# A change to a kernel

A Trainium2 kernel in raw Bass. Each change is traced through the code before it is run; then its result is given, and at the end why.

## The inputs

From the reference program:

~~~python
kernel_name = 'mk_perceiver_d2_seqx_r2_5f44da'
~~~

The reference program's inputs, by name, type and shape:

~~~text
x: float32 [1, 256, 512]
ctx_1024: float32 [1, 25088, 512]
L0_xattn_W: float32 [512, 1024]
L0_xattn_b: float32 [512]
L0_attn_Wqkv: float32 [1536, 512]
L0_attn_bqkv: float32 [1536]
L0_attn_Wo: float32 [512, 512]
L0_attn_bo: float32 [512]
L0_ffn_gate_w: float32 [16, 512]
L0_ffn_gate_bias: float32 [16]
L0_ffn_w1: float32 [16, 384, 512]
L0_ffn_w2: float32 [16, 512, 384]
L0_ffn_w3: float32 [16, 384, 512]
L0_ffn_ws1: float32 [384, 512]
L0_ffn_ws2: float32 [512, 384]
L0_ffn_ws3: float32 [384, 512]
L1_xattn_Wq: float32 [512, 512]
L1_xattn_bq: float32 [512]
L1_xattn_Wk: float32 [512, 512]
L1_xattn_bk: float32 [512]
L1_xattn_Wv: float32 [512, 512]
L1_xattn_bv: float32 [512]
L1_xattn_Wo: float32 [512, 512]
L1_xattn_bo: float32 [512]
L1_attn_w_qkv: float32 [512, 1536]
L1_attn_b_qkv: float32 [1536]
L1_attn_w_o: float32 [512, 512]
L1_attn_b_o: float32 [512]
L1_ffn_gate_w: float32 [512, 8]
L1_ffn_gate_b: float32 [8]
L1_ffn_w1: float32 [8, 512, 2048]
L1_ffn_b1: float32 [8, 2048]
L1_ffn_w2: float32 [8, 2048, 512]
L1_ffn_b2: float32 [8, 512]
L1_ffn_ln_g: float32 [512]
L1_ffn_ln_b: float32 [512]
~~~

## The kernel

This version passes the check below. Parts that the changes do not touch are left out, as marked.

~~~python
from contextlib import ExitStack
import numpy as np
import concourse.bass as bass
from concourse import mybir
P = 128
F32 = mybir.dt.float32
F32R = mybir.dt.float32r
ALU = mybir.AluOpType
ACT = mybir.ActivationFunctionType
AX = mybir.AxisListType
D = 512
NC = 4
NCTX = 25088
GT = 256
NG = NCTX // GT
NT = NCTX // P
NCH = 4 * NT
H = 16
SCALE = float(1.0 / np.sqrt(np.float32(32.0)))
NEG = -1.0e30
C_L0Q, C_L0K, C_L1XQ, C_L1XK, C_L1AQ, C_L1AK = 0, 4, 8, 12, 16, 20
R_L0X, R_L0V, R_L0O, R_XV, R_XO, R_AV, R_AO = range(7)
BSLOT = [0, 1, 2, 3, 0, 1, 2]
# ... lines 24 to 40 left out
    def matmul(self, *a, **k):
        return "matmul", a, k
    def transpose(self, *a, **k):
        return "transpose", a, k
    def activation(self, *a, **k):
        return "activation", a, k
    def tensor_tensor(self, *a, **k):
        return "tensor_tensor", a, k
    def tensor_scalar(self, *a, **k):
        return "tensor_scalar", a, k
    def scalar_tensor_tensor(self, *a, **k):
        return "scalar_tensor_tensor", a, k
    def tensor_reduce(self, *a, **k):
        return "tensor_reduce", a, k
    def tensor_copy(self, *a, **k):
        return "tensor_copy", a, k
    def reciprocal(self, *a, **k):
        return "reciprocal", a, k
    def memset(self, *a, **k):
        return "memset", a, k
# ... lines 61 to 66 left out
    def dma_start(self, *a, **k):
        return "dma_start", a, k
class Queues:
# ... lines 70 to 74 left out
    def op(self, eng, fn, *waits, inc=True):
        waits = [w for w in waits if w is not None]
        if self.chained and eng in ("act", "dve", "pool") and self.n[eng]:
            waits.append((eng, self.n[eng]))
        need = []
        for s, v in waits:
            if self.seen[eng].get(s, 0) < v:
                self.seen[eng][s] = v
                need.append((s, v))
        if inc:
            self.n[eng] += 1
        self.q[eng].append((need, fn(Noted()), eng if inc else None, 1))
        return (eng, self.n[eng])
    def dma(self, fn, sem, *waits):
        need = []
        for s, v in [w for w in waits if w is not None]:
            if self.seen["sp"].get(s, 0) < v:
                self.seen["sp"][s] = v
                need.append((s, v))
        self.n[sem] = self.n.get(sem, 0) + 16
        self.q["sp"].append((need, fn(Noted()), sem, 16))
        return (sem, self.n[sem])
    def play(self, eng, e, sems):
        for need, (name, args, kw), sem, by in self.q[eng]:
            for s, v in need:
                e.wait_ge(sems[s], v)
            ins = CALLS[name](e, args, kw)
            if sem is not None:
                ins.then_inc(sems[sem], by)
def build(nc, a):
    K = Queues()
# ... lines 106 to 119 stand in the diff
        BC = sb("BC", [P, 24])
        ident = sb("ident", [P, P])
        mask0 = sb("mask0", [P, 384])
        mask1 = sb("mask1", [P, 256])
        lt = sb("lt", [P, 256])
        st = sb("st", [P, 2, 6])
        mv = sb("mv", [P, 2, 2])
        rstd = sb("rstd", [P, 2])
# ... lines 128 to 135 stand in the diff
        m_x = dma(lambda e: e.dma_start(X[:, :, :], a["x"]), "d_x")
        m_wkv = dma(lambda e: e.dma_start(WA[:, 0:4096], a["wkv"]), "d_wa")
        m_bc = dma(lambda e: e.dma_start(BC[:, :], a["bcol"]), "d_bc")
        def load_bias(r, *w):
            s = BSLOT[r]
# ... lines 141 to 147 stand in the diff
                                             fill=1.0, base=0, pattern=[[-1, P]], channel_multiplier=1))
        op("pool", lambda e: e.memset(mask0[:, :], 0.0))
        op("pool", lambda e: e.affine_select(out=mask0[:, 0:128], in_=mask0[:, 0:128], compare_op=ALU.is_ge,
                                             fill=NEG, base=0, pattern=[[-1, P]], channel_multiplier=1))
        op("pool", lambda e: e.affine_select(out=mask0[:, 128:256], in_=mask0[:, 128:256], compare_op=ALU.is_ge,
                                             fill=NEG, base=-1, pattern=[[1, P]], channel_multiplier=-1))
        op("pool", lambda e: e.affine_select(out=mask0[:, 256:384], in_=mask0[:, 256:384], compare_op=ALU.is_ge,
                                             fill=NEG, base=0, pattern=[[-1, P]], channel_multiplier=1))
        op("pool", lambda e: e.memset(mask1[:, :], 0.0))
        for w in range(2):
            op("pool", lambda e, w=w: e.memset(mask1[0:64, 128 * w + 64:128 * w + 128], NEG))
            op("pool", lambda e, w=w: e.memset(mask1[64:128, 128 * w:128 * w + 64], NEG))
        op("pool", lambda e: e.memset(lt[:, :], 1.0))
        op("pool", lambda e: e.affine_select(out=lt[:, :].rearrange("p (a b) -> p a b", a=16),
# ... lines 162 to 168 stand in the diff
            m_wsplit = op("dve", lambda e, m=m: e.tensor_tensor(
                WKV[:, 2 * m + 1, :, :], wraw[:, m], WKV[:, 2 * m, :, :].bitcast(F32), ALU.subtract), m_wkv, hi)
        m_wl0 = dma(lambda e: e.dma_start(WA[:, :], a["l0a"]), "d_wa", m_wsplit)
        NP1 = NG // 2
        sums = small[:, 0:4 * NG]
        m_red = []
# ... lines 175 to 189 stand in the diff
            for i in range(2):
                op("dve", lambda e, i=i: e.bn_stats(st[:, i, :], X[:, i, :]), *w)
                m = op("dve", lambda e, i=i: e.bn_aggr(mv[:, i, :], st[:, i, :]))
            op("pool", lambda e: e.tensor_scalar(rstd[:, :], mv[:, :, 1], 1e-5, None, ALU.add), m)
            m = op("pool", lambda e: e.tensor_tensor(rstd[:, :], rstd[:, :], half[:, :], ALU.pow))
            for i in range(2):
                m = op("dve", lambda e, i=i: e.tensor_scalar(
                    XN[:, i, :], X[:, i, :], mv[:, i, 0:1], rstd[:, i:i + 1], ALU.subtract, ALU.mult), m)
            return m
        def transpose_to(dst, src, m_src, *w, roll=0, unroll=0):
            for c in range(NC):
# ... lines 201 to 204 left out
                if c % 2:
                    b = c // 2
                    d = dst[:, 2 * b:2 * b + 2, :]
                    s = bank(b).rearrange("p (c i) -> p c i", c=2)
                    if not roll:
                        out = op("act" if b else "dve", lambda e, d=d, s=s, b=b: (
                            e.activation(d, s, ACT.Copy) if b else e.tensor_copy(d, s)), m)
                    else:
                        op("dve", lambda e, d=d, s=s: e.tensor_copy(d[:, :, 0:256 - roll], s[:, :, roll:256]), m)
                        out = op("dve", lambda e, d=d, s=s: e.tensor_copy(d[:, :, 256 - roll:256], s[:, :, 0:roll]))
                    if not b:
                        first = out
# ... lines 217 to 228 stand in the diff
                                                      start=(c == 0), stop=False), *m_xt, m_l0x, inc=False)
            for c in range(NC):
                m = op("pe", lambda e, i=i, c=c: e.matmul(bank(2 + i), SBC[:, c, :], w0[:, 1, c, :],
# ... lines 232 to 248 stand in the diff
            su = small[:, 16:48].rearrange("p (h i) -> p h i", i=2)
            rc = small[:, 48:80].rearrange("p (h i) -> p h i", i=2)
            m = layernorm(XN, last("pe"))
            m_xt = transpose_to(XT, XN, m, roll=roll)
            for m8 in range(8):
                b = 2 + m8 // 2
                o = 256 * (m8 % 2)
                for c in range(NC):
                    m = op("pe", lambda e, m8=m8, c=c, b=b, o=o: e.matmul(
                        bank(b, o, 256), wq[:, c, 128 * m8:128 * m8 + 128], XT[:, c, :],
                        start=(c == 0), stop=(c == NC - 1)), *m_xt, m_w, inc=(c == NC - 1))
                if m8 % 2:
                    for z in (m8 - 1, m8):
                        oz = 256 * (z % 2)
                        if z < 4:
                            m_q = op("dve", lambda e, z=z, b=b, oz=oz: e.tensor_scalar(
                                QT[:, z, :], bank(b, oz, 256), BC[:, cq + z:cq + z + 1], SCALE, ALU.add, ALU.mult),
                                m, m_bc)
                        else:
                            m_q = op("dve", lambda e, z=z, b=b, oz=oz: e.tensor_scalar(
# ... lines 269 to 277 left out
            for i in range(2):
                m_xb = op("dve", lambda e, i=i: e.tensor_tensor(X[:, i, :], X[:, i, :], BI[:, BSLOT[ro], :], ALU.add),
# ... lines 280 to 282 left out
            m_ex = {}
# ... lines 284 to 328 left out
            m = op("dve", lambda e: e.reciprocal(rc, su), m_ex[3])
            for i in range(2):
                m = op("dve", lambda e, i=i: e.tensor_tensor(
                    AT[:, i, :].rearrange("p (h d) -> p h d", h=H), bank(6 + i).rearrange("p (h d) -> p h d", h=H),
                    rc[:, :, i].unsqueeze(2).to_broadcast([P, H, 32]), ALU.mult), m_pvs[15])
            m_at = transpose_to(ATT, AT, m, m_sm[3], roll=(256 - roll) % 256)
            for i in range(2):
                for c in range(NC):
                    m = op("pe", lambda e, i=i, c=c: e.matmul(
                        bank(2 + i), ATT[:, c, 128 * i:128 * i + 128], wo[:, c, :],
# ... lines 339 to 348 stand in the diff
            for x in range(n):
                vv = v[:, x * E:(x + 1) * E]
                o = vv.unsqueeze(1).to_broadcast([P, E, E])
                s = vv.unsqueeze(2).to_broadcast([P, E, E])
                l = lt[:, :].rearrange("p (a b) -> p a b", a=16)[:, 0:E, 0:E]
                op("dve", lambda e, x=x, o=o, s=s: e.tensor_tensor(g[:, x], o, s, ALU.is_equal))
                op("dve", lambda e, x=x, l=l: e.tensor_tensor(g[:, x], g[:, x], l, ALU.mult), m_const)
# ... lines 356 to 362 stand in the diff
        m_gw = dma(lambda e: e.dma_start(small[:, 0:80], a["l0g"]), "d_g", last("dve"), last("act"))
        m_xt = transpose_to(XT, XNF, m)
        comb = small[:, 80:112].rearrange("p (i n) -> p i n", i=2)
        sc, v, rk, t16 = small[:, 112:128], small[:, 128:144], small[:, 144:160], small[:, 160:176]
        gs, gm, t1 = small[:, 176:180], small[:, 180:184], small[:, 184:185]
        tmp = small[:, 768:1024]
        for i in range(2):
            for c in range(NC):
                m = op("pe", lambda e, i=i, c=c: e.matmul(bank(3, 16 * i, 16), XT[:, c, 128 * i:128 * i + 128],
                                                          gw[:, c, :], start=(c == 0), stop=(c == NC - 1)),
                       *m_xt, m_gw, inc=(c == NC - 1))
        m_gate = m
        for i in range(2):
# ... lines 376 to 383 left out
            gmb = gm.unsqueeze(2).to_broadcast([P, 4, 4])
            v4 = v.rearrange("p (g a) -> p g a", g=4)
            t4 = t16.rearrange("p (g a) -> p g a", g=4)
            op("dve", lambda e: e.tensor_tensor(v4, v4, gmb, ALU.mult))
            op("dve", lambda e: e.tensor_scalar(t4, gmb, -1.0, 1.0e30, ALU.add, ALU.mult))
            op("dve", lambda e: e.tensor_tensor(v, v, t16, ALU.add))
            ranks(rk, v, 16, tmp)
            op("dve", lambda e: e.tensor_scalar(t16, rk, 4.0, None, ALU.is_lt))
            op("dve", lambda e: e.tensor_tensor(t16, t16, sc, ALU.mult))
            op("dve", lambda e: e.tensor_reduce(t1, t16, axis=AX.X, op=ALU.add))
# ... lines 394 to 452 stand in the diff
        for g in range(3):
# ... lines 454 to 472 stand in the diff
        m_pro = last("dve")
        K.chained = False
        nm = small[:, 0:16].rearrange("p (b s) -> p b s", b=4)
        su = small[:, 16:32].rearrange("p (b s) -> p b s", b=4)
# ... lines 477 to 492 stand in the diff
                    n += 1
                    m = op("pe", lambda e, wh=wh, xh=xh, c=c, n=n: e.matmul(
                        bank(4, 0, GT), WKV[:, wh, c, 128 * ch:128 * ch + 128], CTX[:, b, xh, c, :],
                        start=(n == 1), stop=(n == 12)), m_lo[g], m_klo.get(m_kprev[0]), inc=(n == 12))
# ... lines 497 to 512 stand in the diff
                m = op("pe", lambda e, xh=xh, wh=wh, c=c, n=n: e.matmul(
                    bank(5), CTX[:, b, xh, c, j:j + 128], WKV[:, 2 + wh, c, :],
                    start=(n == 0), stop=(n == 11)), m_lo[g], m_vev.get(t - 1), inc=(n == 11))
            if half:
                m_vp[t] = m
        def evac_v(t):
            m_vev[t] = op("dve", lambda e: e.tensor_tensor(V[:, t % 2, :], bank(5), BI[:, BSLOT[R_XV], :], ALU.add),
                          m_vp[t], m_vs.get(4 * (t - 2) + 3), m_bi[R_XV])
        def scores(k):
            t, c = k // 4, k % 4
# ... lines 523 to 532 stand in the diff
            pb = 2 * (k % 2)
            m_mx[k] = op("dve", lambda e: e.tensor_reduce(
                nm[:, b, :].rearrange("p (a s) -> p a s", a=2),
                PB[:, pb:pb + 2, :].rearrange("p a (s i) -> p a s i", s=2), axis=AX.X, op=ALU.max, negate=True),
                m_s[k], m_ex.get(k - 4))
            for s in range(4):
                m = op("act", lambda e, s=s: e.activation(
                    EE[:, b, s, :], bank(pb + s // 2, 256 * (s % 2), 256), ACT.Exp, bias=nm[:, b, s:s + 1],
                    accum_out=su[:, b, s:s + 1]), m_mx[k], m_pv.get(k - 4), m_rc.get(k - 4), inc=(s == 3))
            m_ex[k] = m
        def scale_v(k):
            b, t, c = k % 4, k // 4, k % 4
            m_rc[k] = op("dve", lambda e: e.reciprocal(rc[:, b, :], su[:, b, :]), m_ex[k], m_vs.get(k - 4))
            m_vs[k] = op("pool", lambda e: e.tensor_tensor(
                VS[:, b, :].rearrange("p (s d) -> p s d", s=4),
                V[:, t % 2, 128 * c:128 * c + 128].rearrange("p (s d) -> p s d", s=4),
                rc[:, b, :].unsqueeze(2).to_broadcast([P, 4, 32]), ALU.mult), m_rc[k], m_pv.get(k - 4), m_vev[t])
        def mix(k):
            t, c, b = k // 4, k % 4, k % 4
            for s in range(4):
                m = op("pe", lambda e, s=s: e.matmul(
                    PB[32 * s:32 * s + 32, 6 + c // 2, 256 * (c % 2):256 * (c % 2) + 256],
                    VS[:, b, 32 * s:32 * s + 32], EE[:, b, s, :],
# ... lines 556 to 570 stand in the diff
            g, tt = t // 2, t % 2
            scores(k)
            softmax(k)
            if k >= 1:
# ... lines 575 to 593 stand in the diff
        mix(NCH - 2)
        mix(NCH - 1)
        K.chained = True
        m = m_pv[NCH - 1]
        for b in range(2):
            m2 = op("act" if b else "dve", lambda e, b=b: (
                e.activation(OT[:, 2 * b:2 * b + 2, :].rearrange("p c i -> p (c i)"), bank(6 + b), ACT.Copy) if b
                else e.tensor_copy(OT[:, 0:2, :].rearrange("p c i -> p (c i)"), bank(6))), m)
        m1 = last("dve")
        for i in range(2):
# ... lines 604 to 632 stand in the diff
            for c in range(NC):
                m = op("pe", lambda e, i=i, c=c: e.matmul(bank(3, 8 * i, 8), XT[:, c, 128 * i:128 * i + 128],
                                                          gw[:, c, :], start=(c == 0), stop=(c == NC - 1)),
                       *m_xt, m_b1, inc=(c == NC - 1))
        comb = small[:, 80:96].rearrange("p (i n) -> p i n", i=2)
        lg, rk, t8, mxv, sv = small[:, 112:120], small[:, 120:128], small[:, 128:136], small[:, 136:137], small[:, 137:138]
        m_gate = m
        for i in range(2):
            op("dve", lambda e, i=i: e.tensor_tensor(lg, bank(3, 8 * i, 8), gbb, ALU.add), m_gate, last("act"))
            op("dve", lambda e: e.tensor_scalar(lg, lg, 1.0 / 0.9, None, ALU.mult))
            ranks(rk, lg, 8, tmp[:, 0:64])
            m = op("dve", lambda e: e.tensor_reduce(mxv, lg, axis=AX.X, op=ALU.max, negate=True))
            m = op("act", lambda e: e.activation(t8, lg, ACT.Exp, bias=mxv), m)
            op("dve", lambda e: e.tensor_scalar(rk, rk, 2.0, None, ALU.is_lt))
            op("dve", lambda e: e.tensor_tensor(t8, t8, rk, ALU.mult), m)
# ... lines 648 to 696 stand in the diff
        down1(127)
        K.chained = True
        for i in range(2):
            op("dve", lambda e, i=i: e.bn_stats(st[:, i, :], ACC[:, i, :]))
            m = op("dve", lambda e, i=i: e.bn_aggr(mv[:, i, :], st[:, i, :]))
        op("pool", lambda e: e.tensor_scalar(rstd[:, :], mv[:, :, 1], 1e-5, None, ALU.add), m)
        m = op("pool", lambda e: e.tensor_tensor(rstd[:, :], rstd[:, :], half[:, :], ALU.pow))
        for i in range(2):
            op("dve", lambda e, i=i: e.tensor_scalar(
                ACC[:, i, :], ACC[:, i, :], mv[:, i, 0:1], rstd[:, i:i + 1], ALU.subtract, ALU.mult), m)
            op("dve", lambda e, i=i: e.tensor_tensor(ACC[:, i, :], ACC[:, i, :], lng, ALU.mult), m_ln)
            op("dve", lambda e, i=i: e.tensor_tensor(ACC[:, i, :], ACC[:, i, :], lnb, ALU.add))
            m2 = op("dve", lambda e, i=i: e.tensor_tensor(X[:, i, :], X[:, i, :], ACC[:, i, :], ALU.add))
        m_out = dma(lambda e: e.dma_start(a["out"], X[:, :, :]), "d_out", m2)
        sems = {}
        for s in K.n:
            if s != "sp":
                sems[s] = ctx.enter_context(nc.semaphore("s_" + s))
        block = ctx.enter_context(nc.Block())
        @block.sync
        def _(e):
# ... lines 718 to 720 left out
        def _(e):
            K.play("pe", e, sems)
        @block.scalar
        def _(e):
            K.play("act", e, sems)
        @block.vector
        def _(e):
            K.play("dve", e, sems)
        @block.gpsimd
        def _(e):
            K.play("pool", e, sems)
def layout(inp):
# ... lines 733 to 741 left out
    ctx = f["ctx_1024"].reshape(NG, GT, NC, P).transpose(0, 3, 2, 1).reshape(NG, P, NC * GT)
# ... lines 743 to 746 left out
    w1 = np.concatenate([f["L0_ffn_w1"], f["L0_ffn_ws1"][None]])
    w2 = np.concatenate([f["L0_ffn_w2"], f["L0_ffn_ws2"][None]])
    w3 = np.concatenate([f["L0_ffn_w3"], f["L0_ffn_ws3"][None]])
    l0f = np.stack([flat(rows(w1[e].T), rows(w3[e].T), rows(w2[e].T)) for e in range(17)])
    l1f = []
# ... lines 752 to 785 left out
~~~

## The check

Each version is built for the chip and then run in the instruction-level simulator with its race detector on. The run must end, and the outputs must be finite and agree with the reference within bounds. A version can fail by a data race, a semaphore race, a deadlock, NaN or inf, wrong values, a read of memory that it has not written, or a refusal by the build. The simulator fills memory that was never written with NaN and refuses most reads of bytes that still belong to an earlier tile.

## Change 1, to the kernel above

~~~diff
--- before.py
+++ after.py
@@ -106,14 +106,8 @@
     op, dma = K.op, K.dma
     ctx = ExitStack()
     with ctx:
-        def sb(name, shape, dt=F32):
-            return ctx.enter_context(nc.sbuf_tensor(name, shape, dt))
-        WKV = sb("WKV", [P, 4, NC, D], F32R)
-        CTX = sb("CTX", [P, 2, 2, NC, GT], F32R)
-        KHL = sb("KHL", [P, 2, 2, NC, GT], F32R)
-        QB = sb("QB", [P, 2, NC, 4, 256], F32R)
-        WB = sb("WB", [P, 13824])
-        WA = sb("WA", [P, 8192])
+        def sb(name, shape, dt=F32, over=None):
+            return (over or ctx).enter_context(nc.sbuf_tensor(name, shape, dt))
         X = sb("X", [P, 2, D])
         XT = sb("XT", [P, NC, 256])
         BI = sb("BI", [P, 4, D])
@@ -128,8 +122,11 @@
         half = sb("half", [P, 2])
         small = sb("small", [P, 1024])
         PB = ctx.enter_context(nc.psum_tensor("PB", [P, 8, 512], F32))
-        def wb(o, n):
-            return WB[:, o:o + n]
+        kv_life, life = ExitStack(), ExitStack()
+        WKV = sb("WKV", [P, 4, NC, D], F32R, kv_life)
+        WA = sb("WA", [P, 8192], over=life)
+        W0 = sb("W0", [P, 4096], over=life)
+        AR = sb("AR", [P, 10752], over=life)
         def bank(b, o=0, n=512):
             return PB[:, b, o:o + n]
         K.chained = True
@@ -141,7 +138,7 @@
             return dma(lambda e: e.dma_start(BI[:, s, :], a["brow"][r:r + 1, :].to_broadcast([P, D])),
                        f"d_bi{s}", *w)
         m_bi = {r: load_bias(r) for r in (R_L0X, R_L0V, R_L0O, R_XV)}
-        m_l0x = dma(lambda e: e.dma_start(wb(8192, 4096), a["l0x"]), "d_w0")
+        m_l0x = dma(lambda e: e.dma_start(W0[:, :], a["l0x"]), "d_w0")
         op("pool", lambda e: e.memset(half[:, :], -0.5))
         op("pool", lambda e: e.memset(ident[:, :], 0.0))
         op("pool", lambda e: e.affine_select(out=ident[:, :], in_=ident[:, :], compare_op=ALU.not_equal,
@@ -162,7 +159,7 @@
                                              in_=lt[:, :].rearrange("p (a b) -> p a b", a=16),
                                              compare_op=ALU.is_gt, fill=0.0, base=0,
                                              pattern=[[1, 16], [-1, 16]], channel_multiplier=0))
-        m_const = op("pool", lambda e: e.memset(QB[:, :, :, :, :].bitcast(F32), 0.0))
+        m_const = (op("pool", lambda e: e.memset(small[:, 1000:1024], 0.0)))
         wraw = WA[:, 0:4096].rearrange("p (m c n) -> p m c n", m=2, c=NC)
         for m in range(2):
             hi = op("act", lambda e, m=m: e.activation(WKV[:, 2 * m, :, :], wraw[:, m], ACT.Copy), m_wkv)
@@ -175,15 +172,15 @@
         for n in range(NP1):
             r = n % 4
             m = dma(lambda e, n=n, r=r: e.dma_start(
-                wb(2048 * r, 2048).rearrange("p (g f) -> p g f", g=2),
+                AR[:, 2048 * r:2048 * r + 2048].rearrange("p (g f) -> p g f", g=2),
                 a["ctx"][2 * n:2 * n + 2].rearrange("g p f -> p g f")), f"d_c{r}",
                 m_red[n - 4] if n >= 4 else None)
             m_red.append(op("dve", lambda e, n=n, r=r: e.tensor_reduce(
-                sums[:, 8 * n:8 * n + 8], wb(2048 * r, 2048).rearrange("p (g f) -> p g f", f=GT),
+                sums[:, 8 * n:8 * n + 8], AR[:, 2048 * r:2048 * r + 2048].rearrange("p (g f) -> p g f", f=GT),
                 axis=AX.X, op=ALU.add), m))
         csum = small[:, 400:404]
         op("dve", lambda e: e.tensor_reduce(csum, sums.rearrange("p (g c) -> p c g", c=NC), axis=AX.X, op=ALU.add))
-        SBC = wb(0, 512).rearrange("p (c i) -> p c i", c=NC)
+        SBC = AR[:, 0:512].rearrange("p (c i) -> p c i", c=NC)
         m_sbc = op("dve", lambda e: e.tensor_scalar(SBC, csum.unsqueeze(2).to_broadcast([P, NC, P]),
                                                     1.0 / NCTX, None, ALU.mult))
         def layernorm(XN, *w):
@@ -217,12 +214,12 @@
             return [first, out]
         def last(eng):
             return (eng, K.n[eng])
-        XN = wb(12288, 1024).rearrange("p (i n) -> p i n", i=2)
+        XN = AR[:, 9728:10752].rearrange("p (i n) -> p i n", i=2)
         m = layernorm(XN, m_x)
         m_xt = transpose_to(XT, XN, m)
         for i in range(2):
             m_xb = op("dve", lambda e, i=i: e.tensor_tensor(X[:, i, :], X[:, i, :], BI[:, 0, :], ALU.add), m_bi[R_L0X])
-        w0 = wb(8192, 4096).rearrange("p (m c n) -> p m c n", m=2, c=NC)
+        w0 = W0[:, :].rearrange("p (m c n) -> p m c n", m=2, c=NC)
         for i in range(2):
             for c in range(NC):
                 op("pe", lambda e, i=i, c=c: e.matmul(bank(2 + i), XT[:, c, 128 * i:128 * i + 128], w0[:, 0, c, :],
@@ -232,17 +229,17 @@
                                                           start=False, stop=(c == NC - 1)), m_sbc, inc=(c == NC - 1))
             m_xr = op("dve", lambda e, i=i: e.tensor_tensor(X[:, i, :], X[:, i, :], bank(2 + i), ALU.add), m)
         m_bi[R_XO] = load_bias(R_XO, m_xb)
-        def self_attention(cq, ck, rv, ro, m_w, mask, blocks, roll):
+        def self_attention(WA, AR, cq, ck, rv, ro, m_w, mask, blocks, roll):
             NB = len(blocks)
             W = 128 * NB
-            XN = wb(9728, 1024).rearrange("p (i n) -> p i n", i=2)
-            QT = wb(0, 1024).rearrange("p (c i) -> p c i", c=NC)
-            KT = wb(1024, 1024).rearrange("p (c i) -> p c i", c=NC)
-            V = wb(2048, 1024).rearrange("p (i n) -> p i n", i=2)
-            SM = wb(3072, 2 * 4 * W).rearrange("p (b s w) -> p b s w", b=2, s=4)
-            PT = wb(6144, 4 * W).rearrange("p (s w) -> p s w", s=4)
-            AT = wb(7680, 1024).rearrange("p (i n) -> p i n", i=2)
-            ATT = wb(8704, 1024).rearrange("p (c i) -> p c i", c=NC)
+            XN = AR[:, 9728:9728 + 1024].rearrange("p (i n) -> p i n", i=2)
+            QT = AR[:, 0:0 + 1024].rearrange("p (c i) -> p c i", c=NC)
+            KT = AR[:, 1024:1024 + 1024].rearrange("p (c i) -> p c i", c=NC)
+            V = AR[:, 2048:2048 + 1024].rearrange("p (i n) -> p i n", i=2)
+            SM = AR[:, 3072:3072 + 2 * 4 * W].rearrange("p (b s w) -> p b s w", b=2, s=4)
+            PT = AR[:, 6144:6144 + 4 * W].rearrange("p (s w) -> p s w", s=4)
+            AT = AR[:, 7680:7680 + 1024].rearrange("p (i n) -> p i n", i=2)
+            ATT = AR[:, 8704:8704 + 1024].rearrange("p (c i) -> p c i", c=NC)
             wq = WA[:, 0:6144].rearrange("p (c n) -> p c n", c=NC)
             wo = WA[:, 6144:8192].rearrange("p (c n) -> p c n", c=NC)
             nm = small[:, 0:8].rearrange("p (s i) -> p s i", i=2)
@@ -339,10 +336,10 @@
                         start=(c == 0), stop=(c == NC - 1)), *m_at, inc=(c == NC - 1))
                 op("dve", lambda e, i=i: e.tensor_tensor(X[:, i, :], X[:, i, :], bank(2 + i), ALU.add), m)
             return m_xb
-        m_xb = self_attention(C_L0Q, C_L0K, R_L0V, R_L0O, m_wl0, mask0, [(0, 0), (1, 0), (1, 1)], 0)
+        m_xb = self_attention(WA, AR, C_L0Q, C_L0K, R_L0V, R_L0O, m_wl0, mask0, [(0, 0), (1, 0), (1, 1)], 0)
         m_bi[R_AV] = load_bias(R_AV, m_xb)
         m_bi[R_AO] = load_bias(R_AO, m_xb)
-        m_wl1 = dma(lambda e: e.dma_start(WA[:, :], a["l1a"]), "d_wa", last("pe"))
+        life.close()
         def ranks(dst, v, E, tmp, n=1):
             g = tmp.rearrange("p (g a b) -> p g a b", g=n, a=E)
             t = small[:, 512:512 + n * E * E].rearrange("p (g a b) -> p g a b", g=n, a=E)
@@ -356,7 +353,13 @@
                 op("dve", lambda e, x=x, o=o, s=s: e.tensor_tensor(t[:, x], o, s, ALU.is_gt))
                 op("dve", lambda e, x=x: e.tensor_tensor(g[:, x], g[:, x], t[:, x], ALU.add))
                 op("dve", lambda e, x=x: e.tensor_reduce(dst[:, x * E:(x + 1) * E], g[:, x], axis=AX.X, op=ALU.add))
-        XNF = wb(12544, 1024).rearrange("p (i n) -> p i n", i=2)
+        life = ExitStack()
+        WF = sb("WF", [P, 2, 3, 1536], over=life)
+        WS = sb("WS", [P, 2, 3, 2, 1536], F32R, life)
+        XS = sb("XS", [P, 2, NC, 256], F32R, life)
+        HS = sb("HS", [P, 2, 3, 2, 256], F32R, life)
+        HF = sb("HF", [P, 2, 3, 256], over=life)
+        XNF = WF[:, 1, 0:2, :].rearrange("p m n -> p (m n)")[:, 0:1024].rearrange("p (i n) -> p i n", i=2)
         gw = small[:, 0:64].rearrange("p (c n) -> p c n", c=NC)
         m = layernorm(XNF, last("pe"))
         gb = small[:, 64:80]
@@ -394,59 +397,93 @@
             op("dve", lambda e: e.tensor_scalar(t1, t1, 1e-20, None, ALU.add))
             op("dve", lambda e: e.reciprocal(t1, t1))
             op("dve", lambda e, i=i: e.tensor_scalar(comb[:, i, :], t16, t1, 2.5, ALU.mult, ALU.mult))
-        ring = lambda r: wb(4608 * r, 4608).rearrange("p (m f) -> p m f", m=3)
-        hT = wb(10240, 1536).rearrange("p (r k i) -> p r k i", r=2, k=3)
-        sg = wb(11776, 768).rearrange("p (k i) -> p k i", k=3)
-        m_free, m_y, m_acc, m_h = {}, {}, {}, {}
+        split_xt = lambda XS: (
+            op("dve", lambda e: e.tensor_copy(XS[:, 0], XT[:, :, :]), *m_xt),
+            op("dve", lambda e: e.tensor_tensor(XS[:, 1], XT[:, :, :], XS[:, 0].bitcast(F32), ALU.subtract)))[1]
+        m_xs = split_xt(XS)
         m_start = [last("pe"), last("dve"), last("act")]
         K.chained = False
-        def up0(x):
+        m_hf, m_free, m_acc, m_h, m_w, m_sp, m_dn, m_up = ({} for _ in range(8))
+        def load0(x):
+            m_w[x] = dma(lambda e: e.dma_start(WF[:, x % 2].rearrange("p m f -> p (m f)"), a["l0f"][x]),
+                         f"d_f{x % 2}", m_sp.get((x - 2, 2)), *m_start)
+        def split0(x, m):
             r = x % 2
-            m_w = dma(lambda e, x=x, r=r: e.dma_start(wb(4608 * r, 4608), a["l0f"][x]), f"d_f{r}",
-                      m_free.get(x - 2), *m_start)
-            w1 = ring(r)[:, 0, :].rearrange("p (c n) -> p c n", c=NC)
-            w3 = ring(r)[:, 1, :].rearrange("p (c n) -> p c n", c=NC)
+            hi = op("act", lambda e: e.activation(WS[:, r, m, 0, :], WF[:, r, m, :], ACT.Copy), m_w[x],
+                    (m_up if m < 2 else m_dn).get(x - 2), *m_start)
+            m_sp[x, m] = op("dve", lambda e: e.tensor_tensor(
+                WS[:, r, m, 1, :], WF[:, r, m, :], WS[:, r, m, 0, :].bitcast(F32), ALU.subtract), hi)
+            if m == 2 and x + 2 < 17:
+                load0(x + 2)
+        def up0(x, k):
+            r, n = x % 2, 3 * x + k
+            for u in range(2):
+                q = 0
+                for wh, xh in ((0, 0), (0, 1), (1, 0)):
+                    w = WS[:, r, u, wh, :].rearrange("p (c n) -> p c n", c=NC)
+                    for c in range(NC):
+                        q += 1
+                        m = op("pe", lambda e, w=w, c=c, xh=xh, q=q, u=u: e.matmul(
+                            bank(k, 256 * u, 256), w[:, c, 128 * k:128 * k + 128], XS[:, xh, c, :],
+                            start=(q == 1), stop=(q == 12)), m_sp[x, u], m_hf.get(n - 3), m_xs, inc=(u == 1 and q == 12))
+            m_up[x] = m
+            ms = op("act", lambda e: e.activation(HF[:, 0, k, :], bank(k, 0, 256), ACT.Silu), m, m_hf.get(n - 3),
+                    *m_start)
+            m_hf[n] = op("dve", lambda e: e.tensor_tensor(
+                HF[:, 1, k, :], HF[:, 0, k, :], bank(k, 256, 256), ALU.mult), ms, m_h.get(n - 3))
+            hi = op("dve", lambda e: e.tensor_copy(HS[:, r, k, 0, :], HF[:, 1, k, :]), m_hf[n], m_dn.get(x - 2))
+            m_h[n] = op("pool", lambda e: e.tensor_tensor(
+                HS[:, r, k, 1, :], HF[:, 1, k, :], HS[:, r, k, 0, :].bitcast(F32), ALU.subtract), hi)
+        def down0(x, i):
+            r = x % 2
+            b = 4 + 2 * r + i
+            steps = [(hh, wh, k) for k in range(3) for hh, wh in ((0, 0), (0, 1), (1, 0))]
+            for q, (hh, wh, k) in enumerate(steps):
+                w = WS[:, r, 2, wh, :].rearrange("p (k n) -> p k n", k=3)
+                m = op("pe", lambda e, hh=hh, w=w, k=k, q=q: e.matmul(
+                    bank(b), HS[:, r, k, hh, 128 * i:128 * i + 128], w[:, k, :], start=(q == 0), stop=(q == 8)),
+                    m_h[3 * x + k], m_sp[x, 2], m_acc.get((x - 2, i)), inc=(q == 8))
+            s = comb[:, i, x:x + 1] if x < 16 else 1.0
+            m_acc[x, i] = op("dve", lambda e: e.scalar_tensor_tensor(
+                out=X[:, i, :], in0=bank(b), scalar=s, in1=X[:, i, :], op0=ALU.mult, op1=ALU.add),
+                m, m_acc.get((x - 1, i)), *m_start)
+            m_dn[x] = m
+        load0(0)
+        load0(1)
+        for m in range(3):
+            split0(0, m)
+        for x in range(17):
             for k in range(3):
-                n = 3 * x + k
-                for u, w in enumerate((w1, w3)):
-                    for c in range(NC):
-                        m = op("pe", lambda e, u=u, w=w, c=c, k=k: e.matmul(
-                            bank(k, 256 * u, 256), w[:, c, 128 * k:128 * k + 128], XT[:, c, :],
-                            start=(c == 0), stop=(c == NC - 1)), m_w, m_h.get(n - 3), inc=(u == 1 and c == NC - 1))
-                ms = op("act", lambda e, k=k: e.activation(sg[:, k, :], bank(k, 0, 256), ACT.Silu), m, m_h.get(n - 3),
-                        *m_start)
-                m_h[n] = op("dve", lambda e, k=k, r=r: e.tensor_tensor(
-                    hT[:, r, k, :], sg[:, k, :], bank(k, 256, 256), ALU.mult), ms, m_free.get(x - 2))
-        def down0(x):
-            r = x % 2
-            w2 = ring(r)[:, 2, :].rearrange("p (k n) -> p k n", k=3)
-            for i in range(2):
-                b = 4 + 2 * r + i
-                for k in range(3):
-                    m = op("pe", lambda e, i=i, k=k, b=b, r=r, w2=w2: e.matmul(
-                        bank(b), hT[:, r, k, 128 * i:128 * i + 128], w2[:, k, :], start=(k == 0), stop=(k == 2)),
-                        m_h[3 * x + k], m_acc.get((x - 2, i)), inc=(k == 2))
-                s = comb[:, i, x:x + 1] if x < 16 else 1.0
-                m_acc[x, i] = op("dve", lambda e, i=i, b=b, s=s: e.scalar_tensor_tensor(
-                    out=X[:, i, :], in0=bank(b), scalar=s, in1=X[:, i, :], op0=ALU.mult, op1=ALU.add),
-                    m, m_acc.get((x - 1, i)), *m_start)
-            m_free[x] = m
-        for x in range(17):
-            up0(x)
-            if x:
-                down0(x - 1)
-        down0(16)
+                up0(x, k)
+                if x and k:
+                    down0(x - 1, k - 1)
+                if x + 1 < 17:
+                    split0(x + 1, k)
+        down0(16, 0)
+        down0(16, 1)
         K.chained = True
-        raw = lambda r: wb(1024 * r, 1024)
-        V = wb(3072, 1024).rearrange("p (b n) -> p b n", b=2)
-        VS = wb(4096, 512).rearrange("p (b n) -> p b n", b=4)
-        EE = wb(4608, 4096).rearrange("p (b s i) -> p b s i", b=4, s=4)
-        OT = wb(8704, 1024).rearrange("p (c i) -> p c i", c=NC)
-        wq = wb(9728, 2048).rearrange("p (c n) -> p c n", c=NC)
-        wo = wb(11776, 2048).rearrange("p (c n) -> p c n", c=NC)
-        XNX = wb(4608, 1024).rearrange("p (i n) -> p i n", i=2)
-        m_end = [last("pe"), last("dve"), last("act")]
-        m_wx = dma(lambda e: e.dma_start(wb(9728, 4096), a["l1x"]), "d_w0", *m_end)
+        life.close()
+        life = ExitStack()
+        CTX = sb("CTX", [P, 3, 2, NC, GT], F32R, life)
+        KHL = sb("KHL", [P, 2, 2, NC, GT], F32R, life)
+        STK = sb("STK", [P, 2, 4, NC, GT], F32R, life)
+        QS = sb("QS", [P, 4, NC, 256], F32R, life)
+        RAW = sb("RAW", [P, 3, NC * GT], over=life)
+        V = sb("V", [P, 2, D], over=life)
+        VS = sb("VS", [P, 4, P], over=life)
+        EE = sb("EE", [P, 4, 4, 256], over=life)
+        OT = sb("OT", [P, NC, 256], over=life)
+        WO = sb("WO", [P, NC, D], over=life)
+        raw = lambda r: RAW[:, r, :]
+        wq = EE[:, 0:2].rearrange("p b s i -> p (b s i)").rearrange("p (c n) -> p c n", c=NC)
+        XNX = EE[:, 2].rearrange("p s i -> p (s i)").rearrange("p (i n) -> p i n", i=2)
+        qf = EE[:, 3].rearrange("p c i -> p (c i)")
+        QHL = KHL
+        wo = WO
+        m_end = [last("pe"), last("dve"), last("act"), last("pool")]
+        m_wx = dma(lambda e: e.dma_start(wq, a["l1x"][:, 0:2048].rearrange("p (c n) -> p c n", c=NC)), "d_w0", *m_end)
+        m_wo = dma(lambda e: e.dma_start(WO[:, :, :], a["l1x"][:, 2048:4096].rearrange("p (c n) -> p c n", c=NC)),
+                   "d_x", *m_end)
         m_raw, m_lo = {}, {}
         def load_ctx(g):
             m_raw[g] = dma(lambda e: e.dma_start(raw(g % 3), a["ctx"][g]), f"d_c{g % 3}", m_lo.get(g - 3), *m_end)
@@ -454,19 +491,25 @@
             load_ctx(g)
         m = layernorm(XNX, *m_end)
         m_xt = transpose_to(XT, XNX, m)
-        qf = OT
         for c4 in range(NC):
             for c in range(NC):
                 m = op("pe", lambda e, c=c, c4=c4: e.matmul(
                     bank(2 + c4, 0, 256), wq[:, c, 128 * c4:128 * c4 + 128], XT[:, c, :],
                     start=(c == 0), stop=(c == NC - 1)), *m_xt, m_wx, inc=(c == NC - 1))
-            op("dve", lambda e, c4=c4: e.tensor_scalar(
-                qf[:, c4, :], bank(2 + c4, 0, 256), BC[:, C_L1XQ + c4:C_L1XQ + c4 + 1], SCALE, ALU.add, ALU.mult), m)
+            m = op("dve", lambda e, c4=c4: e.tensor_scalar(
+                qf[:, 256 * c4:256 * c4 + 256], bank(2 + c4, 0, 256), BC[:, C_L1XQ + c4:C_L1XQ + c4 + 1], SCALE,
+                ALU.add, ALU.mult), m)
+        hl = [KHL[:, 0, h].rearrange("p c j -> p (c j)") for h in range(2)]
+        op("dve", lambda e: e.tensor_copy(hl[0], qf))
+        m = op("dve", lambda e: e.tensor_tensor(hl[1], qf, hl[0].bitcast(F32), ALU.subtract))
+        def stack(dst, src, kinds, sem, *w):
             for s in range(4):
-                q = slice(32 * s, 32 * s + 32)
-                op("dve", lambda e, c4=c4, s=s, q=q: e.tensor_copy(QB[q, 0, c4, s, :], qf[q, c4, :]), m_const)
-                m_q = op("dve", lambda e, c4=c4, s=s, q=q: e.tensor_tensor(
-                    QB[q, 1, c4, s, :], qf[q, c4, :], QB[q, 0, c4, s, :].bitcast(F32), ALU.subtract))
+                for q in range(4):
+                    m = dma(lambda e, s=s, q=q: e.dma_start(
+                        dst[32 * q:32 * q + 32, s, :, :].bitcast(F32),
+                        src[32 * s:32 * s + 32, kinds[q], :, :].bitcast(F32)), sem, *w)
+            return m
+        m_q = stack(QS, KHL[:, 0], (0, 0, 1, 1), "d_q", m)
         for i in range(2):
             op("dve", lambda e, i=i: e.tensor_tensor(X[:, i, :], X[:, i, :], BI[:, BSLOT[R_XO], :], ALU.add),
                m_bi[R_XO])
@@ -477,16 +520,16 @@
         rc = small[:, 32:48].rearrange("p (b s) -> p b s", b=4)
         m_khi, m_klo, m_kp, m_vp, m_vev, m_vs, m_ex, m_mx, m_rc, m_pv, m_s = ({} for _ in range(11))
         def split_ctx(g):
-            b = g % 2
+            b = g % 3
             hi = op("dve", lambda e: e.tensor_copy(CTX[:, b, 0, :, :].rearrange("p c j -> p (c j)"), raw(g % 3)),
-                    m_raw[g], m_vp.get(2 * (g - 2) + 1), m_kp.get((g - 2, 3)))
+                    m_raw[g], m_vp.get(2 * (g - 3) + 1), m_kp.get((g - 3, 3)))
             m_lo[g] = op("pool", lambda e: e.tensor_tensor(
                 CTX[:, b, 1, :, :].rearrange("p c j -> p (c j)"), raw(g % 3),
                 CTX[:, b, 0, :, :].rearrange("p c j -> p (c j)").bitcast(F32), ALU.subtract), hi)
             if g + 3 < NG:
                 load_ctx(g + 3)
         def project_k(g, ch):
-            b = g % 2
+            b = g % 3
             n = 0
             for wh, xh in ((0, 0), (0, 1), (1, 0)):
                 for c in range(NC):
@@ -497,16 +540,20 @@
             m_kp[g, ch] = m
             m_kprev[0] = (g, ch)
         m_kprev = [None]
+        m_stk = {}
+        def stack_k(g):
+            m_stk[g] = stack(STK[:, g % 2], KHL[:, g % 2], (0, 1, 0, 1), f"d_s{g % 2}", m_klo[g, 3],
+                             m_s.get(8 * (g - 2) + 7))
         def evac_k_hi(g, ch):
             m_khi[g, ch] = op("act", lambda e: e.activation(
                 KHL[:, g % 2, 0, ch, :], bank(4, 0, GT), ACT.Identity, bias=BC[:, C_L1XK + ch:C_L1XK + ch + 1]),
-                m_kp[g, ch])
+                m_kp[g, ch], m_stk.get(g - 2), m_q)
         def evac_k_lo(g, ch):
             m_klo[g, ch] = op("dve", lambda e: e.scalar_tensor_tensor(
                 out=KHL[:, g % 2, 1, ch, :], in0=bank(4, 0, GT), scalar=BC[:, C_L1XK + ch:C_L1XK + ch + 1],
                 in1=KHL[:, g % 2, 0, ch, :].bitcast(F32), op0=ALU.add, op1=ALU.subtract), m_khi[g, ch])
         def project_v(t, half):
-            g, b, j = t // 2, (t // 2) % 2, 128 * (t % 2)
+            g, b, j = t // 2, (t // 2) % 3, 128 * (t % 2)
             steps = [(xh, wh, c) for xh, wh in ((0, 0), (0, 1), (1, 0)) for c in range(NC)]
             for n in range(6 * half, 6 * half + 6):
                 xh, wh, c = steps[n]
@@ -523,10 +570,9 @@
             g, b, j = t // 2, (t // 2) % 2, 128 * (t % 2)
             for s in range(4):
                 o = bank(2 * (k % 2) + s // 2, 256 * (s % 2), 256)
-                for n, (kh, qh) in enumerate(((0, 0), (0, 1), (1, 0))):
-                    m = op("pe", lambda e, o=o, kh=kh, qh=qh, s=s, n=n: e.matmul(
-                        o, KHL[:, b, kh, c, j:j + 128], QB[:, qh, c, s, :], start=(n == 0), stop=(n == 2)),
-                        m_klo[g, c], m_ex.get(k - 2), m_pro, inc=(s == 3 and n == 2))
+                m = op("pe", lambda e, o=o, s=s: e.matmul(
+                    o, STK[:, b, s, c, j:j + 128], QS[:, s, c, :], start=True, stop=True),
+                    m_stk[g], m_ex.get(k - 2), m_pro, m_q, inc=(s == 3))
             m_s[k] = m
         def softmax(k):
             b = k % 4
@@ -556,15 +602,17 @@
                     start=(t == 0 and c % 2 == 0), stop=(t == NT - 1), skip_group_check=True),
                     m_vs[k], m_ex[k], inc=(s == 3))
             m_pv[k] = m
-        split_ctx(0)
-        for ch in range(4):
-            project_k(0, ch)
-            evac_k_hi(0, ch)
-            evac_k_lo(0, ch)
+        for g in range(2):
+            split_ctx(g)
+            for ch in range(4):
+                project_k(g, ch)
+                evac_k_hi(g, ch)
+                evac_k_lo(g, ch)
+            stack_k(g)
         project_v(0, 0)
         project_v(0, 1)
         evac_v(0)
-        split_ctx(1)
+        split_ctx(2)
         lo_due = []
         for k in range(NCH):
             t, c = k // 4, k % 4
@@ -575,19 +623,21 @@
                 scale_v(k - 1)
             for due in lo_due:
                 evac_k_lo(*due)
+            if k % 8 == 7 and g + 2 < NG:
+                stack_k(g + 2)
             lo_due = []
             if c % 2 == 0:
-                if g + 1 < NG:
+                if g + 2 < NG:
                     ch = 2 * tt + c // 2
-                    project_k(g + 1, ch)
-                    evac_k_hi(g + 1, ch)
-                    lo_due.append((g + 1, ch))
+                    project_k(g + 2, ch)
+                    evac_k_hi(g + 2, ch)
+                    lo_due.append((g + 2, ch))
             elif t + 1 < NT:
                 project_v(t + 1, c // 2)
                 if c == 3:
                     evac_v(t + 1)
-                    if tt == 0 and g + 2 < NG:
-                        split_ctx(g + 2)
+                    if tt == 0 and g + 3 < NG:
+                        split_ctx(g + 3)
             if k >= 2:
                 mix(k - 2)
         scale_v(NCH - 1)
@@ -604,29 +654,44 @@
             for c in range(NC):
                 m = op("pe", lambda e, i=i, c=c: e.matmul(
                     bank(2 + i), OT[:, c, 128 * i:128 * i + 128], wo[:, c, :],
-                    start=(c == 0), stop=(c == NC - 1)), m1, m2, m_wx, m_ex[NCH - 1], inc=(c == NC - 1))
+                    start=(c == 0), stop=(c == NC - 1)), m1, m2, m_wo, m_ex[NCH - 1], inc=(c == NC - 1))
             op("dve", lambda e, i=i: e.tensor_tensor(X[:, i, :], X[:, i, :], bank(2 + i), ALU.add), m)
-        self_attention(C_L1AQ, C_L1AK, R_AV, R_AO, m_wl1, mask1, [(0, 0), (1, 1)], 64)
+        life.close()
+        kv_life.close()
+        life = ExitStack()
+        RW = sb("RW", [P, 3, 4096], over=ctx)
+        WL = sb("WL", [P, 8192], over=life)
+        AL = sb("AL", [P, 10752], over=life)
+        m_wl1 = dma(lambda e: e.dma_start(WL[:, :], a["l1a"]), "d_wa", last("pe"), last("dve"), last("act"),
+                    last("pool"))
+        m_wf, m_done, m_sp = {}, {}, {}
+        NPC = 32
+        def load_piece(n, *w):
+            m_wf[n] = dma(lambda e: e.dma_start(RW[:, n % 3, :], a["l1f"][n]), f"d_f{n % 3}",
+                          m_sp.get((n - 3, 1)), *w)
+        for n in range(3):
+            load_piece(n, m_wl1)
+        self_attention(WL, AL, C_L1AQ, C_L1AK, R_AV, R_AO, m_wl1, mask1, [(0, 0), (1, 1)], 64)
         m_end = [last("pe"), last("dve"), last("act")]
-        XNM = WA[:, 0:1024].rearrange("p (i n) -> p i n", i=2)
-        lng, lnb = WA[:, 1024:1536], WA[:, 1536:2048]
-        b2 = WA[0:8, 2048:2560]
-        b1 = WA[:, 2560:2688]
-        gw = WA[:, 2688:2720].rearrange("p (c n) -> p c n", c=NC)
-        gbb = WA[:, 2720:2728]
-        pT = WA[0:8, 2816:3072].rearrange("p (i n) -> p i n", i=2)
-        m_ln = dma(lambda e: e.dma_start(WA[:, 1024:2048].rearrange("p (a n) -> p a n", a=2),
-                                         a["lngb"].unsqueeze(0).to_broadcast([P, 2, D])), "d_w0", *m_end)
+        life.close()
+        life = ctx
+        WS1 = sb("WS1", [P, 2, 2, 2, 2048], F32R, life)
+        XS1 = sb("XS1", [P, 2, NC, 256], F32R, life)
+        HS1 = sb("HS1", [P, 4, 2, 256], F32R, life)
+        HF1 = sb("HF1", [P, 4, 256], over=life)
+        LN = sb("LN", [P, 2, D], over=life)
+        MS = sb("MS", [P, 1024], over=life)
+        ACC = sb("ACC", [P, 2, D], over=life)
+        XNM = sb("XNM", [P, 2, D], over=life)
+        lng, lnb = LN[:, 0], LN[:, 1]
+        b2 = MS[0:8, 0:512]
+        b1 = MS[:, 512:640]
+        gw = MS[:, 640:672].rearrange("p (c n) -> p c n", c=NC)
+        gbb = MS[:, 672:680]
+        pT = MS[0:8, 768:1024].rearrange("p (i n) -> p i n", i=2)
+        m_ln = dma(lambda e: e.dma_start(LN[:, :, :], a["lngb"].unsqueeze(0).to_broadcast([P, 2, D])), "d_w0", *m_end)
         m_b2 = dma(lambda e: e.dma_start(b2, a["b2"]), "d_x", *m_end)
-        m_b1 = dma(lambda e: e.dma_start(WA[:, 2560:2728], a["l1g"]), "d_g", *m_end)
-        m_wf = {}
-        m_done = {}
-        NPC = 32
-        def load_piece(n):
-            m_wf[n] = dma(lambda e: e.dma_start(wb(4096 * (n % 3), 4096), a["l1f"][n]), f"d_f{n % 3}",
-                          m_done.get(n - 3), *m_end)
-        for n in range(3):
-            load_piece(n)
+        m_b1 = dma(lambda e: e.dma_start(MS[:, 512:680], a["l1g"]), "d_g", *m_end)
         m = layernorm(XNM, *m_end)
         m_xt = transpose_to(XT, XNM, m)
         for i in range(2):
@@ -648,49 +713,67 @@
             op("dve", lambda e: e.tensor_reduce(sv, t8, axis=AX.X, op=ALU.add))
             op("dve", lambda e: e.reciprocal(sv, sv))
             m_cb = op("dve", lambda e, i=i: e.tensor_scalar(comb[:, i, :], t8, sv, None, ALU.mult))
-        ACC = WA[:, 3072:4096].rearrange("p (i n) -> p i n", i=2)
         for i in range(2):
             m = op("pe", lambda e, i=i: e.transpose(PB[0:8, 2, 128 * i:128 * i + 128], comb[:, i, :], ident[:, :]), m_cb)
         m = op("dve", lambda e: e.tensor_copy(pT, PB[0:8, 2, 0:256].rearrange("p (i n) -> p i n", i=2)), m)
         for i in range(2):
             m2 = op("pe", lambda e, i=i: e.matmul(bank(4 + i), pT[:, i, :], b2, start=True, stop=True), m, m_b2)
             op("dve", lambda e, i=i: e.tensor_copy(ACC[:, i, :], bank(4 + i)), m2, *m_end)
-        hT = wb(12288, 1024).rearrange("p (r i) -> p r i", r=4)
-        m_start = [last("dve")]
+        m_xs = split_xt(XS1)
+        m_start = [last("dve"), last("act"), last("pe")]
         K.chained = False
-        m_g, m_dn, m_acc = {}, {}, {}
+        m_g, m_h, m_dn, m_up, m_acc = {}, {}, {}, {}, {}
+        def split1(n, w):
+            src = RW[:, n % 3, 2048 * w:2048 * w + 2048]
+            for p in range(2):
+                z = slice(1024 * p, 1024 * p + 1024)
+                hi = op("act", lambda e, z=z: e.activation(WS1[:, n % 2, w, 0, z], src[:, z], ACT.Copy), m_wf[n],
+                        (m_dn if w else m_up).get(4 * (n - 2) + 3), *m_start)
+                m_sp[n, w] = op("dve", lambda e, z=z: e.tensor_tensor(
+                    WS1[:, n % 2, w, 1, z], src[:, z], WS1[:, n % 2, w, 0, z].bitcast(F32), ALU.subtract), hi)
+            if w and n + 3 < NPC:
+                load_piece(n + 3)
         def up1(n):
             pc, f = n // 4, n % 4
-            e_ = n // 16
-            w1 = wb(4096 * (pc % 3), 2048).rearrange("p (c n) -> p c n", c=NC)
-            for c in range(NC):
-                m = op("pe", lambda e, c=c, f=f, n=n, w1=w1: e.matmul(
-                    bank(n % 4, 0, 256), w1[:, c, 128 * f:128 * f + 128], XT[:, c, :],
-                    start=(c == 0), stop=(c == NC - 1)), m_wf[pc], m_g.get(n - 4), *m_start, inc=(c == NC - 1))
-            m_g[n] = op("act", lambda e, n=n: e.activation(
-                hT[:, n % 4, :], bank(n % 4, 0, 256), ACT.Gelu, bias=b1[:, n:n + 1]), m, m_dn.get(n - 4), *m_start)
+            q = 0
+            for wh, xh in ((0, 0), (0, 1), (1, 0)):
+                w1 = WS1[:, pc % 2, 0, wh, :].rearrange("p (c n) -> p c n", c=NC)
+                for c in range(NC):
+                    q += 1
+                    m = op("pe", lambda e, c=c, w1=w1, xh=xh, q=q: e.matmul(
+                        bank(n % 4, 0, 256), w1[:, c, 128 * f:128 * f + 128], XS1[:, xh, c, :],
+                        start=(q == 1), stop=(q == 12)), m_sp[pc, 0], m_g.get(n - 4), m_xs, *m_start, inc=(q == 12))
+            m_up[n] = m
+            m_g[n] = op("act", lambda e: e.activation(
+                HF1[:, n % 4, :], bank(n % 4, 0, 256), ACT.Gelu, bias=b1[:, n:n + 1]), m, m_h.get(n - 4), *m_start)
+            hi = op("dve", lambda e: e.tensor_copy(HS1[:, n % 4, 0, :], HF1[:, n % 4, :]), m_g[n], m_dn.get(n - 4))
+            m_h[n] = op("pool", lambda e: e.tensor_tensor(
+                HS1[:, n % 4, 1, :], HF1[:, n % 4, :], HS1[:, n % 4, 0, :].bitcast(F32), ALU.subtract), hi)
         def down1(n):
             pc, f = n // 4, n % 4
-            e_, fc = n // 16, n % 16
-            w2 = wb(4096 * (pc % 3) + 2048, 2048).rearrange("p (f n) -> p f n", f=4)
+            x, fc = n // 16, n % 16
             for i in range(2):
-                b = 4 + 2 * (e_ % 2) + i
-                m = op("pe", lambda e, i=i, f=f, n=n, w2=w2, b=b: e.matmul(
-                    bank(b), hT[:, n % 4, 128 * i:128 * i + 128], w2[:, f, :], start=(fc == 0), stop=(fc == 15)),
-                    m_g[n], m_acc.get((e_ - 2, i)), inc=(i == 1))
+                b = 4 + 2 * (x % 2) + i
+                for q, (hh, wh) in enumerate(((0, 0), (0, 1), (1, 0))):
+                    w2 = WS1[:, pc % 2, 1, wh, :].rearrange("p (f n) -> p f n", f=4)
+                    m = op("pe", lambda e, i=i, b=b, q=q, hh=hh, w2=w2: e.matmul(
+                        bank(b), HS1[:, n % 4, hh, 128 * i:128 * i + 128], w2[:, f, :],
+                        start=(fc == 0 and q == 0), stop=(fc == 15 and q == 2)),
+                        m_h[n], m_sp[pc, 1], m_acc.get((x - 2, i)), inc=(i == 1 and q == 2))
             m_dn[n] = m
-            if f == 3:
-                m_done[pc] = m
-                if pc + 3 < NPC:
-                    load_piece(pc + 3)
             if fc == 15:
                 for i in range(2):
-                    b = 4 + 2 * (e_ % 2) + i
-                    m_acc[e_, i] = op("dve", lambda e, i=i, b=b, e_=e_: e.scalar_tensor_tensor(
-                        out=ACC[:, i, :], in0=bank(b), scalar=comb[:, i, e_:e_ + 1], in1=ACC[:, i, :],
-                        op0=ALU.mult, op1=ALU.add), m, m_acc.get((e_ - 1, i)), *m_start)
+                    b = 4 + 2 * (x % 2) + i
+                    m_acc[x, i] = op("dve", lambda e, i=i, b=b: e.scalar_tensor_tensor(
+                        out=ACC[:, i, :], in0=bank(b), scalar=comb[:, i, x:x + 1], in1=ACC[:, i, :],
+                        op0=ALU.mult, op1=ALU.add), m, m_acc.get((x - 1, i)), *m_start)
+        split1(0, 0)
+        split1(0, 1)
         for n in range(128):
             up1(n)
+            pc, f = n // 4, n % 4
+            if pc + 1 < NPC and f in (1, 2):
+                split1(pc + 1, f - 1)
             if n >= 2:
                 down1(n - 2)
         down1(126)
~~~

### Trace

1. The diff, in its order.
- Allocation: `sb` gains `over`. `WKV` moves to `kv_life`; `WA`, `W0`, `AR` go in `life`.
- `m_const` becomes a memset of `small[:, 1000:1024]`; the context sums use four 2048-wide slots of `AR`.
- `self_attention` takes `WA, AR`; `life.close()` follows layer 0 attention.
- Layer 0 FFN: `WF`, `WS`, `XS`, `HS`, `HF`, banks 0-2 and 4-7, semaphores `d_f0`, `d_f1`.
- Cross attention: three-slot `CTX`, `STK`, `QS`, `stack`, semaphores `d_q`, `d_s0`, `d_s1`, and `m_wo` on `d_x`.
- Pipeline: the K projection runs two groups ahead.
- Layer 1: `RW`, `WL`, `AL`, then `WS1`, `XS1`, `HS1`, `HF1`, `LN`, `MS`, `ACC`, `XNM`.

2. Does everything fit? Fixed tensors per partition: `X` 4096, `XT` 4096, `BI` 8192, `BC` 96, `ident` 512, masks 2560, `lt` 1024, statistics and `half` 80, `small` 4096, together 24752. `WKV` adds 32768, giving 57520. Phase one adds 92160: 149680. The FFN adds 36864+73728+8192+12288+6144 = 137216: 194736. Cross attention adds 24576+16384+32768+16384+12288+4096+2048+16384+4096+8192 = 137216, again 194736. Layer 1 attention is 24752+49152+32768+43008 = 149680; its FFN is 73904+65536+36864 = 176304. The Trainium skill's SBUF page gives about 208 KiB usable, 212992 bytes, so each fits.

3. Is the closing order sound? `life` lies above `kv_life` and closes first each time. `RW` is entered in `ctx` only after both are closed, and `WL`/`AL` close above it.

4. Phase one. For W=384, `SM` spans 3072..6144, `PT` 6144..7680, and `XN` ends at 10752, the size of `AR`. The small memset overlaps `tmp`, which the DVE writes in `ranks`. The pool is chained and the DVE has already waited on later `rstd` pool operations, so the memset is ordered first.

5. Reuse after the first close. `XNF` lies in old weight bytes; `layernorm(XNF, last("pe"))` waits for the last weight reader. `load0` waits on `m_start`, taken after the transposes and the split. `XS` is written under `*m_xt`, so both evacuations of `XT` have landed.

6. FFN loop, x=0. `split0(0,0..2)` precedes it; split 2 issues `load0(2)` into slot 0 after `m_sp[0,2]`. The DVE subtracts wait for the ACT copies, so all readers of the slot are done. For x=5, k=2, `down0(4,1)` comes before `split0(6,2)`. That split reads `m_dn.get(4)`, now the i=1 token, while splits 0 and 1 wait on `m_up[4]`, already the k=2 value. At x=16 no split is issued and `down0(16,0)`, `down0(16,1)` finish the work.

7. `HF` and `HS`: are same-engine reads covered with chaining off? `hi` waits on `m_hf[n]`; the pool subtract waits on `hi`. `HF[:, 1, k]` is rewritten after `m_h.get(n - 3)`, and `HS` slot r after `m_dn.get(x - 2)`. Bank k is rewritten after `m_hf.get(n - 3)`, whose DVE read follows the ACT read. The second `start` in bank k comes after the u=0 sum is complete, so clearing its written-bits loses nothing. Banks 4+2r+i wait for `m_acc.get((x - 2, i))`.

8. The query setup. `wq` fills `EE[:, 0:2]`, 2048 elements; `XNX` is slot 2, `qf` slot 3. `hl` fills `KHL[:, 0]`, and 16 DMAs copy it into `QS` behind the lo token. Can K overwrite the source early? `evac_k_hi` carries `m_q`, the full `d_q` count of 256, and lo follows hi.

9. The stacked product. K kinds are (0,1,0,1), Q kinds (0,0,1,1): quarters give hi·hi, lo·hi, hi·lo, lo·lo over one head's 32 rows, a contraction of 128. All of `QS` and `STK` is written: four s by four q by 32 partitions. The DMAs bitcast both sides to F32, so no cast arises. Values agree with the old three terms plus a tiny fourth.

10. Can a partial `d_s` count satisfy a wait? Sixteen DMAs add 256, and waits use only the total. The skill's DMA page warns about shared counts with transfers in flight. Here `stack_k(g+2)` waits on `m_s[8g+7]`, whose scores waited on `m_stk[g]`; earlier increments are therefore complete. The same wait protects `STK[:, g % 2]`.

11. The K pipeline. At k=0,2,4,6 `project_k(2, 0..3)` runs; the last lo evacuation is issued at k=7, before `stack_k(2)`. Its hi evacuations wait on `m_stk[0]`, so `KHL[0]` has been read. Scores at k=16 need `m_stk[2]`. At a middle g=40, k=327 stacks group 42; the last stacked is 97, at k=767. Bank 4 waits on the preceding lo token, always already recorded.

12. `CTX` slots. `split_ctx(3)` runs at k=3, after `project_v(1,1)` records `m_vp[1]`; it waits on `m_vp[1]` and `m_kp[0,3]`. Slot 0 has no later reader. SP runs in order: `load_ctx(g+6)` waits on `m_lo[g+3]`, whose raw load and whose `m_stk` ancestors stand earlier on SP. No cycle appears.

13. Output projection waits on `m_wo`. `m_wl1` waits on all four engines; the `RW` loads wait on `m_wl1`. Attention's first `AL` write waits on PE, which followed the OT copies and the VS work. Old stack DMAs were consumed by the scores.

14. Layer 1 FFN. `split1(pc+1,1)` at n=4pc+2 needs `m_dn[4pc-1]`, issued at n=4pc+1. Piece n+3 waits on `m_sp[n,1]`. `HF1` waits `m_h.get(n - 4)`, `HS1` waits `m_dn.get(n - 4)`, banks wait `m_g` and `m_acc`. Piece 31 is split at n=121 and 122; `down1(126)` and `down1(127)` end it. `MS[:, 512:680]` holds 128+32+8 = 168 columns, as before.

15. Could the builder refuse F32R matmul operands that DMAs wrote? The values were rounded by DVE or ACT first; the Trainium skill does not say that a producer is checked. This remains the largest unknown.

16. No fault was found. The riskiest new access is the DMA read of `KHL` against its rewrite, closed by `m_kp[g, ch], m_stk.get(g - 2), m_q`. The forecast is a pass, with an unseen builder rule or a missed ordering as the remaining risk.

Verdict before the run: it passes the check (chance of passing: 80 in 100).

### Result

The version passed the check.

## Why change 1 passed

A near version failed with a data race:

~~~text
RaceCondition: Single-core race (core 0)
WRITE(WS) without proper synchronization with prior op READ(WS) which is PE instruction #388, but this WRITE is only synchronized with PE instructions through #385.
Prior Instruction I-2688 :  PE Matmult out=[dt.float32@PB_set+2560:[[4096, 128], [1, 512]]] in=[dt.float32r@WS_set+6144:[[18432, 128], [1, 512]], dt.float32r@HS_set+384:[[3072, 128], [1, 128]]] start_tensor_calc=False stop_tensor_calc=False tile_size=(128, 128) tile_position=(0, 0) 
[cut]
~~~

From that version to this one:

~~~diff
--- before.py
+++ after.py
@@ -456,8 +456,8 @@
             for k in range(3):
                 up0(x, k)
+                if x and k:
+                    down0(x - 1, k - 1)
                 if x + 1 < 17:
                     split0(x + 1, k)
-                if x and k:
-                    down0(x - 1, k - 1)
         down0(16, 0)
         down0(16, 1)
~~~

The closest place is the reuse of a `WS` slot in the layer 0 FFN. `split0(x + 1, 2)` overwrites the `w2` halves of slot `(x + 1) % 2`, which `down0(x - 1, ...)` reads. In its own wait list the only token against those reads is `m_dn.get(x - 2)` evaluated for `x + 1`, that is `m_dn[x - 1]`.

That entry is filled by `m_dn[x] = m` once per `down0` call, so it holds the i=0 token after the first call and the i=1 token after the second. The lookup happens when the queue is built. This version issues `down0(x - 1, k - 1)` before `split0(x + 1, k)`, so at k=2 the split receives the i=1 token.

The near version had the two swapped. At k=2 it found only the token from k=1, and the i=1 matmuls were unguarded.

The message matches. `WS_set+6144` is slot 0, m=2, high half; `HS_set+384` is k=0, low half, columns from 128, so i=1; `PB_set+2560` is bank 5. That is a `down0(x, 1)` matmul for even x. The write to `WS` that raced with it was "only synchronized with PE instructions through #385", short of #388.

The rule comes from code and message: a token covers PE work only up to the instruction that carries it.

On a chip. No chip run of this version is shown, and a pass in the simulator leaves that open.

The trace in hindsight. The forecast was right. Step 6 decided it: at x=5, k=2 "`down0(4,1)` comes before `split0(6,2)`", so `m_dn.get(4)` is "now the i=1 token". The near run shows this order is what matters. Step 16 named the `KHL` rewrite as riskiest; its guard holds, but the near run broke at `WS`. The pass settles step 15's doubt for this kernel: its `F32R` operands filled by DMA were accepted. It also confirms that the allocations in step 2 fit the build.

To carry over. When a wait looks up a token in a dictionary that several calls overwrite, check that the last reader's call has been issued before the lookup, above all where split and consume calls are interleaved.
